# A change to a kernel

A Trainium2 kernel in raw Bass. Each change is traced through the code before it is run; then its result is given, and at the end why.

## The inputs

From the reference program:

~~~python
kernel_name = 'mk_macaron_d1_jaxref_r8_5b4eb3'
~~~

The reference program's inputs, by name, type and shape:

~~~text
L0_attn_u: float32 [8, 512, 128]
L0_attn_W_in: float32 [296, 128]
L0_attn_conv_w: float32 [160, 1, 4]
L0_attn_conv_b: float32 [160]
L0_attn_dt_bias: float32 [8]
L0_attn_A_log: float32 [8]
L0_attn_Dskip: float32 [8]
L0_attn_ln_w: float32 [256]
L0_attn_ln_b: float32 [256]
L0_attn_W_out: float32 [128, 256]
L0_ffn_router_w: float32 [128, 8]
L0_ffn_router_b: float32 [8]
L0_ffn_routed_w1: float32 [8, 128, 64]
L0_ffn_routed_w3: float32 [8, 128, 64]
L0_ffn_routed_w2: float32 [8, 64, 128]
L0_ffn_shared_w1: float32 [2, 128, 64]
L0_ffn_shared_w3: float32 [2, 128, 64]
L0_ffn_shared_w2: float32 [2, 64, 128]
~~~

## The kernel

This version passes the check below. Parts that the changes do not touch are left out, as marked.

~~~python
import concourse.bass as bass
from concourse import mybir
from contextlib import ExitStack
F32 = mybir.dt.float32
F32R = mybir.dt.float32r
BF16 = mybir.dt.bfloat16
ALU = mybir.AluOpType
ACT = mybir.ActivationFunctionType
AX = mybir.AxisListType
P = 128
B, L, D = 8, 512, 128
SEQ_TILES = L // P
# ... lines 13 to 16 left out
HEADS, HDIM, STATE, TAPS = 8, 16, 16, 4
CHUNK = 32
BLOCKS = P // CHUNK
CHUNKS = L // CHUNK
HALF = HEADS * HDIM
# ... lines 22 to 26 left out
        self.engine, self.sem, self.base, self.most, self.n = engine, sem, base, most, 0
    def mark(self, instruction):
        self.n += 1
        instruction.then_inc(self.sem, 1)
    def ready(self):
        if self.n:
            self.engine.wait_ge(self.sem, self.base + self.n)
    def link(self, instruction):
        self.mark(instruction)
        self.ready()
# ... lines 37 to 40 left out
def split_mm(pe, out, w_hi, w_lo, x_hi, x_lo, start, stop):
    pe.matmul(out, w_hi, x_hi, start=start, stop=False)
    pe.matmul(out, w_hi, x_lo, start=False, stop=False)
    return pe.matmul(out, w_lo, x_hi, start=False, stop=stop)
# ... lines 45 to 48 left out
class Norm:
    def __init__(self, nc, R, ctx, tag):
        def sb(name, shape):
            return [ctx.enter_context(nc.sbuf_tensor(f"{tag}_{name}{p}", shape, F32)) for p in range(2)]
# ... lines 53 to 57 left out
        self.own, self.ve_ready, self.rstd_ready, self.xn_ready = (
            ctx.enter_context(nc.semaphore(f"{tag}_{n}")) for n in ("norm_own", "ve_ready", "rstd_ready", "xn_ready"))
# ... lines 60 to 68 left out
    def moments(self, dve, s, p, tiles=range(SEQ_TILES)):
        for t in tiles:
            if t == 0:
                dve.wait_ge(self.own, s * 2 + 1)
                settle(dve, self.settled)
            i = dve.bn_aggr(self.mv[p][:, t, 0:2], self.stats_of[:, t, :])
            if t == SEQ_TILES - 1:
                i.then_inc(self.own, 1)
    def variance(self, dve, s, p):
        dve.wait_ge(self.own, s * 2 + 2)
        dve.tensor_reduce(self.ve[p][:, :], self.mv[p][:, :, 1:3], AX.X, ALU.add).then_inc(self.ve_ready, 1)
    def power(self, pool, s, p):
        pool.wait_ge(self.ve_ready, s + 1)
        pool.tensor_tensor(self.rstd[p][:, :], self.ve[p][:, :], self.mhalf, ALU.pow).then_inc(self.rstd_ready, 1)
        pool.tensor_scalar(self.nmean[p][:, :], self.mv[p][:, :, 0], -1.0, None, ALU.mult).then_inc(self.rstd_ready, 1)
        pool.wait_ge(self.rstd_ready, s * 3 + 2)
        pool.tensor_tensor(self.shift[p][:, :], self.nmean[p][:, :], self.rstd[p][:, :], ALU.mult).then_inc(self.rstd_ready, 1)
# ... lines 86 to 93 left out
    def scaled(self, act, s, p, tiles=range(SEQ_TILES)):
        for t in tiles:
            if t == 0:
                act.wait_ge(self.rstd_ready, s * 3 + 3)
            i = act.activation(self.xn[p][:, t:t + 1, :], self.x(s, t), ACT.Identity, bias=self.shift[p][:, t:t + 1],
                               scale=self.rstd[p][:, t:t + 1])
            if t == SEQ_TILES - 1:
                i.then_inc(self.xn_ready, 1)
# ... lines 102 to 105 left out
class Gates:
    OPS = 18
    def __init__(self, routing, dve, s, p, bank):
        self.r, self.dve, self.s, self.p, self.bank = routing, dve, s, p, bank
        self.own = Own(dve, routing.gate_own, s * self.OPS, self.OPS)
# ... lines 111 to 126 left out
    def mark(self, k):
        self.chain(lambda: self.dve.tensor_tensor(self.r.one[:, :, k, :], self.r.key[:, :, :], over_experts(self.r.km[:, :]), ALU.is_equal))
# ... lines 129 to 151 left out
class Routing:
    def __init__(self, nc, R, ctx, tag, norm):
        def sb(name, shape, dt=F32):
            return ctx.enter_context(nc.sbuf_tensor(f"{tag}_{name}", shape, dt))
        self.R, self.norm = R, norm
        self.xh = [sb(f"xh{p}", [P, L], F32R) for p in range(2)]
        self.xl = [sb(f"xl{p}", [P, L], F32R) for p in range(2)]
        self.biased, self.eq = sb("biased", [P, SEQ_TILES, E]), sb("eq", [P, SEQ_TILES, E])
# ... lines 160 to 172 left out
    def x_turn(self, pe, s, p, bank):
        pe.wait_ge(self.norm.xn_ready, s + 1)
        for t in range(SEQ_TILES):
            i = pe.transpose(bank[:, t * P:(t + 1) * P], self.norm.xn[p][:, t, :], self.R["ident"])
        i.then_inc(self.xT_ready, 1)
    def x_high(self, act, s, p, bank):
        act.wait_ge(self.xT_ready, s + 1)
        act.activation(self.xh[p][:, :], bank[:, :], ACT.Copy).then_inc(self.xh_ready, 1)
# ... lines 181 to 183 left out
    def router(self, pe, s, p, bank):
        pe.wait_ge(self.xl_ready, s + 1)
        for t in range(SEQ_TILES):
            tile = slice(t * P, (t + 1) * P)
            out = bank[:, t * 2 * E:(t + 1) * 2 * E]
            pe.matmul(out, self.xh[p][:, tile], self.R["rw_parts"][:, :], start=(t == 0), stop=False, skip_group_check=True)
            i = pe.matmul(out, self.xl[p][:, tile], self.R["rw_parts"][:, :], start=False, stop=True, skip_group_check=True)
        i.then_inc(self.logits_ready, 1)
# ... lines 192 to 198 left out
class Ffn:
# ... lines 200 to 202 left out
        self.R, self.X, self.norm, self.routing, self.tiles = R, R["X"], norm, routing, tiles
        self.PT, self.PS, self.PB, self.PD = (R["bank"][k] for k in banks[0:4])
        self.PG, self.PU = ([R["bank"][k] for k in banks[4:8:2]], [R["bank"][k] for k in banks[5:8:2]])
        self.gTp_ready, self.gT_ready = sem("gTp_ready"), sem("gT_ready")
        self.up_ready, self.sil_ready, self.prod_ready = sem("up_ready"), sem("sil_ready"), sem("prod_ready")
        self.bc_ready, self.h_ready, self.hh_ready, self.hl_ready = (
            sem("bc_ready"), sem("h_ready"), sem("hh_ready"), sem("hl_ready"))
# ... lines 210 to 227 left out
        def sb(name, shape, dt=F32):
            return ctx.enter_context(nc.sbuf_tensor(f"ffn_{name}", shape, dt))
# ... lines 230 to 249 left out
    def gpsimd(self, pool):
        h, hh, hl, norm, routing = self.tiles.h, self.tiles.hh, self.tiles.hl, self.norm, self.routing
# ... lines 252 to 254 left out
        def step(s, p):
# ... lines 256 to 263 left out
        o.low_part, o.step = low_part, step
        return o
    def scalar(self, act):
        gT, sil, h, hh, oT = (self.tiles.gT, self.tiles.sil, self.tiles.h, self.tiles.hh, self.tiles.oT)
        norm, routing, CREDIT, chunk, buf = self.norm, self.routing, self.CREDIT, self.chunk, self.buf
# ... lines 269 to 287 left out
        def step(s, p):
# ... lines 289 to 304 left out
        o.gates_out, o.silu, o.high_part, o.out_copy, o.step = gates_out, silu, high_part, out_copy, step
        return o
    def vector(self, dve):
        sil, pr, h, hh, hl = self.tiles.sil, self.tiles.pr, self.tiles.h, self.tiles.hh, self.tiles.hl
        norm, routing, CREDIT, chunk, buf = self.norm, self.routing, self.CREDIT, self.chunk, self.buf
# ... lines 310 to 332 left out
        def step(s, p, first=False):
# ... lines 334 to 368 left out
        o.product, o.gated, o.residual, o.last_low, o.step = product, gated, residual, last_low, step
        return o
    def tensor(self, pe):
        R, gT, hh, hl, oT = self.R, self.tiles.gT, self.tiles.hh, self.tiles.hl, self.tiles.oT
        xh, xl, spots, ident = self.routing.xh, self.routing.xl, self.routing.spots, self.R["ident"]
        routing, CREDIT, chunk, buf = self.routing, self.CREDIT, self.chunk, self.buf
        PT, PS, PB, PD, PG, PU = self.PT, self.PS, self.PB, self.PD, self.PG, self.PU
# ... lines 376 to 417 left out
        def step(s, p):
# ... lines 419 to 445 left out
CORE_COLUMNS = P + 2 * SEQ_TILES + 2 * E
def constants():
    import numpy as np
    row = np.arange(P)
    made = {"ident": np.eye(P),
            "mhalf": np.full((P, SEQ_TILES), -0.5),
            "euler": np.full((P, SEQ_TILES), np.exp(1.0)),
            "order": np.tile(E - np.arange(E), (P, 1)),
# ... lines 454 to 456 left out
    made |= {
# ... lines 458 to 460 left out
        "own_block": block[:, None] == np.arange(BLOCKS),
        "causal": inner[:, None] <= np.arange(CHUNK),
        "causal_block": same & (inner[:, None] <= inner),
# ... lines 464 to 469 stand in the diff
    for name, a in made.items():
        CONSTANTS[name] = (at, a.shape[1])
        at += a.shape[1]
    return np.ascontiguousarray(np.concatenate([a.astype(np.float32) for a in made.values()], axis=1))
def allocate(nc, R, ins, ctx):
    def sb(name, shape, dt=F32):
        return ctx.enter_context(nc.sbuf_tensor(name, shape, dt))
# ... lines 477 to 481 left out
        R[name] = R["const"][:, at:at + n]
# ... lines 483 to 486 left out
        R[name] = sb(name, shape, dt)
    R["spots"] = [sb(f"spots{p}", [P, SEQ_TILES, P]) for p in range(2)]
    R["bank"] = [ctx.enter_context(nc.psum_tensor(f"bank{k}", [P, 512], F32)) for k in range(8)]
def R_ZERO(R, n=1):
    return R["X"][:, TILES, 0:n]
class Loading:
    def __init__(self, nc, R, ins, ctx):
        NU = PAIRS * P
        self.R, self.ins = R, ins
        self.wg, self.wu, self.wd, self.wd_half = (
            ctx.enter_context(nc.sbuf_tensor(f"{n}_in", [P, NU], F32)) for n in ("wg", "wu", "wd", "wd_half"))
        (self.core_in, self.router_in, self.bias_in, self.zeros_ready, self.wg_in, self.wu_in, self.wd_in, self.hi_ready, self.halved,
         self.router_split, self.up_split, self.down_split, self.gates_spreader, self.router_high) = (
            ctx.enter_context(nc.semaphore(n)) for n in (
# ... lines 501 to 507 left out
    def sync(self, sp):
        self.load_x(sp, 0)
        self.load_x(sp, 1)
        for w, which, loaded in ((self.wg, "w1", self.wg_in), (self.wu, "w3", self.wu_in)):
            v = w[:, :].rearrange("p (e h) -> p e h", h=H)
            sp.dma_start(v[:, 0:SHARED, :], self.ins[f"L0_ffn_shared_{which}"].rearrange("e d h -> d e h")).then_inc(loaded, 16)
            sp.dma_start(v[:, SHARED:, :], self.ins[f"L0_ffn_routed_{which}"].rearrange("e d h -> d e h")).then_inc(loaded, 16)
        v = self.wd[:, :].rearrange("p (j d) -> p j d", d=D)
        sp.dma_start(v[:, 0:1, :], self.ins["L0_ffn_shared_w2"].rearrange("(j e) h d -> (e h) j d", e=2)).then_inc(self.wd_in, 16)
        sp.dma_start(v[:, 1:, :], self.ins["L0_ffn_routed_w2"].rearrange("(j e) h d -> (e h) j d", e=2)).then_inc(self.wd_in, 16)
        for s in range(2, B):
            self.load_x(sp, s)
    def scalar_loads(self, act):
        R, ins = self.R, self.ins
# ... lines 522 to 543 left out
        R = self.R
# ... lines 545 to 554 left out
    def vector_up(self, dve, n):
        name, src = (("wg", self.wg), ("wu", self.wu))[n]
# ... lines 557 to 563 left out
class MambaWeights:
    def __init__(self, nc, R, ins, ctx):
        def sb(name, shape, dt=F32):
            R[name] = ctx.enter_context(nc.sbuf_tensor(name, shape, dt))
            return R[name]
        def tmp(name, shape, dt=F32):
            return ctx.enter_context(nc.sbuf_tensor(name, shape, dt))
        def sems(names):
# ... lines 572 to 578 stand in the diff
        sb("wo_y", [P, D])
        sb("out_bias", [P, D])
# ... lines 581 to 584 left out
        sb("after_r", [P, P], F32R)
        sb("cb_x", [P, 1])
# ... lines 587 to 593 stand in the diff
        self.lnw, self.lnb = tmp("lnw", [P, 2]), tmp("lnb", [P, 2])
        self.alog, self.dskip, self.dcol8 = tmp("alog", [P, HEADS]), tmp("dskip", [P, HEADS]), tmp("dcol8", [P, HEADS])
        (self.cleared, self.rows_in, self.small, self.own_skip, self.turned, self.high_parts, self.dt_split, self.raw_ready,
         self.wo_ready, self.mean_ready, self.wo_z_ready, self.z_turned, self.rate_exp, self.weights_ready, self.rate_ready,
         self.conv_split, self.taps_ready, self.centred) = sems(
            "cleared rows_in small own_skip turned high_parts dt_split "
            "raw_ready wo_ready mean_ready wo_z_ready z_turned rate_exp weights_ready rate_ready conv_split taps_ready centred")
        bk = R["bank"]
# ... lines 602 to 609 stand in the diff
        R, ins = self.R, self.ins
        W_in, conv_w, conv_b = ins["L0_attn_W_in"], ins["L0_attn_conv_w"], ins["L0_attn_conv_b"]
        B0, C0, DT0 = 2 * HALF, 2 * HALF + STATE, 2 * HALF + 2 * STATE
        def col(v):
            return v.rearrange("(p o) -> p o", o=1)
        def row(v):
            return v.rearrange("(o e) -> o e", o=1).to_broadcast([P, HEADS])
        loads = [(R["const"][:, CORE_COLUMNS:], ins["constants"][:, CORE_COLUMNS:]),
# ... lines 618 to 636 stand in the diff
            sp.dma_start(dst, src).then_inc(self.small, 16)
    def scalar_taps(self, act):
# ... lines 639 to 645 stand in the diff
        R = self.R
        dve.wait_ge(self.small, self.loads[1])
# ... lines 648 to 651 left out
    def scalar_rate(self, act):
        act.wait_ge(self.small, self.loads[1])
# ... lines 654 to 660 stand in the diff
    def scalar_dt(self, act):
        act.wait_ge(self.turned, 3)
        act.activation(self.R["wdt_parts"][:, 0:HEADS], self.dt_bank[:, 0:HEADS], ACT.Copy).then_inc(self.high_parts, 1)
    def scalar_z(self, act):
        act.wait_ge(self.z_turned, 1)
        act.activation(self.R["wz_hi"][:, :], self.z_bank[:, 2 * D:4 * D], ACT.Copy).then_inc(self.high_parts, 1)
    def vector_rate(self, dve):
        R = self.R
# ... lines 669 to 671 left out
        dve.tensor_tensor(R["own_rate"][:, :, :],
                          R["decay_rate"][:, :].rearrange("p (o h) -> p o h", o=1).to_broadcast([P, BLOCKS, HEADS]),
                          R["own_block"].rearrange("p (c o) -> p c o", o=1).to_broadcast([P, BLOCKS, HEADS]), ALU.mult)\
# ... lines 675 to 681 stand in the diff
        dve.tensor_tensor(self.R["wx_lo"][:, :], self.x_bank[:, :], self.R["wx_hi"][:, :], ALU.subtract)\
            .then_inc(self.conv_split, 1)
    def vector_dt(self, dve):
        dve.wait_ge(self.high_parts, 3)
        dve.tensor_tensor(self.R["wdt_parts"][:, HEADS:2 * HEADS], self.dt_bank[:, 0:HEADS],
                          self.R["wdt_parts"][:, 0:HEADS], ALU.subtract).then_inc(self.dt_split, 1)
    def vector_raw(self, dve):
        dve.tensor_copy(self.wo_raw[:, :], self.wo_bank[:, D:3 * D]).then_inc(self.raw_ready, 1)
# ... lines 690 to 695 left out
    def vector_centre(self, dve):
        dve.wait_ge(self.mean_ready, 1)
        dve.tensor_tensor(self.wo_z[:, :], self.wo[:, D:2 * D], self.mean_bank[:, 0:D], ALU.subtract).then_inc(self.wo_z_ready, 1)
        dve.tensor_tensor(self.R["wo_y"][:, :], self.wo[:, 0:D], self.mean_bank[:, 0:D], ALU.subtract)
        dve.tensor_copy(self.R["out_bias"][:, :], self.mean_bank[:, D:2 * D]).then_inc(self.centred, 1)
    def vector_z(self, dve):
        dve.wait_ge(self.high_parts, 4)
        dve.tensor_tensor(self.R["wz_lo"][:, :], self.z_bank[:, 2 * D:4 * D], self.R["wz_hi"][:, :], ALU.subtract)\
# ... lines 704 to 712 stand in the diff
        i.then_inc(self.turned, 1)
    def turn_rest(self, pe):
        ident = self.R["ident"]
# ... lines 716 to 719 left out
        i.then_inc(self.turned, 1)
# ... lines 721 to 729 left out
    def z_to_output(self, pe):
        pe.wait_ge(self.wo_z_ready, 1)
        pe.matmul(self.z_bank[:, 3 * D:4 * D], self.rz[:, :], self.wo_z[:, :], start=True, stop=True).then_inc(self.z_turned, 1)
class MambaSignals:
    def __init__(self, nc, ctx):
# ... lines 735 to 743 stand in the diff
    @staticmethod
    def start(engine, made):
        for one in made:
            engine.sem_inc(one, 1)
def mamba_stage(nc, R, ctx, signals, norm, loading):
    X, bk = R["X"], R["bank"]
    def sb(name, shape, dt=F32):
        return ctx.enter_context(nc.sbuf_tensor(f"m_{name}", shape, dt))
    def sems(names):
        return [ctx.enter_context(nc.semaphore(f"m_{n}")) for n in names.split()]
    TH = SEQ_TILES * HEADS
    NC = BLOCKS * STATE
    PAD = TAPS - 1
    xn, xn_ready = norm.xn, norm.xn_ready
    xh = [sb(f"xh{p}", [P, PAD + L], F32R) for p in range(2)]
    xl = [sb(f"xl{p}", [P, PAD + L], F32R) for p in range(2)]
    raw, neg, u, v, w, q, pos = (sb(n, [P, TH]) for n in ("raw", "neg", "u", "v", "w", "q", "pos"))
    dt = [sb(f"dt{p}", [P, TH]) for p in range(2)]
    at, at_own = sb("at", [P, TH]), sb("at_own", [P, BLOCKS, TH])
    ecd = [sb(f"ecd{p}", [P, 2 * TH]) for p in range(2)]
    amask, aB = sb("amask", [P, P]), sb("aB", [P, CHUNKS * HGROUPS])
# ... lines 765 to 770 stand in the diff
    a_parts = [sb(f"a_{k}", [P, CHUNKS * HGROUPS], F32R) for k in ("hi", "lo")]
    Rg = [[sb(f"Rg{g}{k}", [P, CHUNKS, CHUNK], F32R) for k in ("hi", "lo")] for g in range(HGROUPS)]
    Eg = [rows[:, 0:L] for rows in (loading.wg, loading.wu)]
# ... lines 774 to 781 left out
    PS = bk[1]
    PXT, PX, PBT, PST = bk[3], bk[3], bk[3], bk[3]
    PSTT, PYO, PBC, PGR = bk[4], bk[4], bk[4], bk[4]
# ... lines 785 to 796 stand in the diff
    own_time, own_out, own_decay, own_parts, pads_cleared, xb_cleared = sems(
        "own_time own_out own_decay own_parts pads_cleared xb_cleared")
    TIME_OPS, OUT_OPS = 15, 2
    def now(engine, *which):
        s, which = which[-1], which[:-1]
        for one in which:
            engine.wait_ge(one, s + 2)
    def before(engine, *which):
        s, which = which[-1], which[:-1]
        for one in which:
            engine.wait_ge(one, s + 1)
    def tiles(a, n=D):
        return a[:, :].rearrange("p (t d) -> p t d", d=n)
    def tile(t):
        return slice(t * P, (t + 1) * P)
    def spread_block(c, b):
# ... lines 813 to 823 stand in the diff
        def out_power(s):
            now(pool, ve2_ready, s)
            pool.tensor_tensor(rstd2[:, :], ve2[:, :], R["mhalf"], ALU.pow).then_inc(rstd2_ready, 1)
        def spread_decays(s):
# ... lines 828 to 831 left out
            pool.tensor_tensor(a_parts[1][:, :], aB[:, :], a_parts[0][:, :], ALU.subtract).then_inc(own_parts, 1)
# ... lines 833 to 842 left out
        def add_bias(s):
            pool.wait_ge(xn_ready, s + 1)
            seq = X[:, bass.ds(s * SEQ_TILES, SEQ_TILES), :]
            pool.tensor_tensor(seq, seq, R["out_bias"][:, :].rearrange("p (o d) -> p o d", o=1)
                               .to_broadcast([P, SEQ_TILES, D]), ALU.add).then_inc(bias_added, 1)
        def c_masked(s):
            now(pool, cb_ready, s)
            before(pool, yoff_ready, s)
            pool.tensor_tensor(tiles(Cm, P), tiles(Cc, P),
                               R["own_chunk"][0:NC, :].rearrange("p (o l) -> p o l", o=1)
                               .to_broadcast([NC, SEQ_TILES, P]), ALU.mult).then_inc(cm_ready, 1)
        def states(s):
            now(pool, scan_done, s)
            before(pool, stt_ready, s)
            settle(pool, R["settled"])
# ... lines 858 to 866 stand in the diff
        o = Ops()
        o.clear, o.out_power, o.spread_decays, o.add_bias, o.states, o.c_masked, o.step = (
            clear, out_power, spread_decays, add_bias, states, c_masked, step)
        return o
    def scalar(act):
        def x_high(s, p, bank=PXT):
            now(act, xT_ready, s)
            act.activation(xh[p][:, PAD:], bank[:, :], ACT.Copy).then_inc(xh_ready, 1)
        def dt_exp(s):
            now(act, neg_ready, s)
            act.activation(u[:, :], neg[:, :], ACT.Exp).then_inc(exp_ready, 1)
        def decays(s, p):
            now(act, total_ready, s)
            act.activation(ecd[p][:, :], PS[:, SUM0:SUM0 + 2 * TH], ACT.Exp).then_inc(decay_ready, 1)
        def carries(s):
            before(act, scan_done, s)
            act.activation(carry[:, :, 1:], PS[:, 257:256 + CHUNKS].rearrange("p (o c) -> p o c", o=1)
                           .to_broadcast([P, STATE, CHUNKS - 1]), ACT.Exp).then_inc(carry_ready, 1)
        def states_copy(s):
            now(act, stt_ready, s)
            before(act, yoff_ready, s)
            act.activation(STs[:, :], PSTT[0:NC, :], ACT.Copy).then_inc(states_copied, 1)
        def y_copy(s):
            now(act, yt_ready, s)
            before(act, o_ready, s)
            act.activation(yT[:, :], PYT[:, :], ACT.Copy).then_inc(yT_ready, 1)
        def x_out(s, bank=PX):
            now(act, x_ready, s)
            before(act, y_ready, s)
            act.activation(xc[:, :], bank[:, :], ACT.Silu, bias=R["cb_x"][:, 0:1]).then_inc(xc_ready, 1)
# ... lines 897 to 902 stand in the diff
            act.activation(Cc[:, :], PBC[0:NC, :], ACT.Silu, bias=R["cb_bc"][0:NC, 0:1])
            act.activation(Bc[:, :], PBC[NC:NC + STATE, :], ACT.Silu, bias=R["cb_bc"][NC:NC + STATE, 0:1])\
                .then_inc(cb_ready, 1)
        def exps(s):
# ... lines 907 to 910 left out
        def spread_x(s, blocks=range(BLOCKS), last=BLOCKS - 1):
# ... lines 912 to 914 left out
            for c in blocks:
                for b in range(BLOCKS):
                    dst, src = spread_block(c, b)
                    i = act.activation(dst, src, ACT.Copy)
            if blocks[-1] == last:
                i.then_inc(xb_ready, 1)
        def cleared():
            act.wait_ge(xb_cleared, 1)
# ... lines 923 to 942 stand in the diff
            return a[:, at:at + TH].rearrange("p (h o) -> p h o", o=1).to_broadcast([P, TH, HDIM])
        def per_head(a):
            return a[:, :].rearrange("p (h o) -> p h o", o=HDIM)
        def x_low(s, p, bank=PXT):
            now(dve, xh_ready, s)
            dve.tensor_tensor(xl[p][:, PAD:], bank[:, :], xh[p][:, PAD:], ALU.subtract).then_inc(xl_ready, 1)
        class TimeSteps:
# ... lines 950 to 956 left out
            def row(self, a):
                return a[:, :].rearrange("p (o h) -> p o h", o=1).to_broadcast([P, SEQ_TILES, HEADS])
            def biased(self):
                now(dve, dt_ready, self.s)
                return dve.tensor_tensor(self.th(v), self.part(1), self.row(R["dt_bias"]), ALU.add)
            def raw(self):
                return dve.tensor_tensor(self.th(raw), self.part(0), self.th(v), ALU.add)
            def negative(self):
                return dve.scalar_tensor_tensor(neg[:, :], raw[:, :], -1.0, raw[:, :], ALU.mult, ALU.min)\
                    .then_inc(neg_ready, 1)
            def positive(self):
                dve.tensor_scalar(pos[:, :], raw[:, :], 0.0, None, ALU.max)
            def plus_two(self):
                now(dve, exp_ready, self.s)
                return dve.tensor_scalar(v[:, :], u[:, :], 2.0, None, ALU.add)
            def inverse(self):
                return dve.reciprocal(w[:, :], v[:, :])
            def ratio(self):
                return dve.tensor_tensor(v[:, :], u[:, :], w[:, :], ALU.mult)
            def square(self):
                return dve.tensor_tensor(w[:, :], v[:, :], v[:, :], ALU.mult)
            def term(self, k):
                if k == len(ARTANH) - 1:
                    return dve.tensor_scalar(q[:, :], w[:, :], ARTANH[k], None, ALU.mult)
                return dve.scalar_tensor_tensor(q[:, :], q[:, :], ARTANH[k], w[:, :] if k else v[:, :], ALU.add, ALU.mult)
# ... lines 982 to 1019 left out
        def y_moments(s, t):
# ... lines 1021 to 1027 left out
        def y_variance(s):
# ... lines 1029 to 1085 left out
        def scan(s):
# ... lines 1087 to 1089 left out
            dve.tensor_tensor_scan(after_chunk[:, :, :].rearrange("p n c -> p (n c)"),
                                   carry[:, :, :].rearrange("p n c -> p (n c)"), PST[:, 0:STATE * CHUNKS],
                                   0.0, ALU.mult, ALU.add).then_inc(scan_done, 1)
        def time_lines(g, s, p, back):
            def apart(i, work, *args):
                g.own.mark(i)
                if work in (y_moments, y_variance):
                    if back:
                        work(s - 1, *args)
# ... lines 1099 to 1116 stand in the diff
        def masked_product(s, g):
            if g == 0:
                now(dve, g_spread, s)
# ... lines 1120 to 1122 left out
        def spread_x(s, c):
            now(dve, xdt_ready, s)
            settle(dve, R["settled"])
            for b in range(BLOCKS):
                dst, src = spread_block(c, b)
                dve.tensor_copy(dst, src)
        def begin_times(s, p, bank=PS):
# ... lines 1130 to 1135 left out
        def first_time_lines(g):
            def apart(i, work, *args):
                g.own.mark(i)
                if work:
                    work(*args)
                g.own.ready()
# ... lines 1142 to 1153 left out
            apart(g.softplus(), None)
            g.decay()
            g.own.close()
# ... lines 1157 to 1173 stand in the diff
            residual(s - 1)
            xdt_product(s, p)
# ... lines 1176 to 1190 left out
    def tensor(pe):
# ... lines 1192 to 1195 left out
        def x_turn(s, p, bank=PXT):
            pe.wait_ge(xn_ready, s + 1)
            four(lambda t: bank[:, tile(t)], lambda t: xn[p][:, t, :], R["ident"], xT_ready)
        def times(s, p, bank=PS):
            now(pe, xl_ready, s)
            if bank is PS:
                before(pe, carry_ready, s)
                before(pe, ab_ready, s)
            for t in range(SEQ_TILES):
                out, tt = bank[:, t * 2 * HEADS:(t + 1) * 2 * HEADS], slice(PAD + t * P, PAD + (t + 1) * P)
                pe.matmul(out, xh[p][:, tt], R["wdt_parts"][:, :], start=(t == 0), stop=False, skip_group_check=True)
                i = pe.matmul(out, xl[p][:, tt], R["wdt_parts"][:, :], start=False, stop=True, skip_group_check=True)
            i.then_inc(dt_ready, 1)
        def sums(s):
# ... lines 1210 to 1214 left out
        def totals(s):
# ... lines 1216 to 1218 left out
        def conv(out, w, p, done, taps=range(TAPS)):
            for k in taps:
                i = split_mm(pe, out, R[f"{w}_hi"][:, tile(k)], R[f"{w}_lo"][:, tile(k)], xh[p][:, k:k + L],
                             xl[p][:, k:k + L], k == 0, k == TAPS - 1)
            if k == TAPS - 1:
                i.then_inc(done, 1)
# ... lines 1225 to 1229 left out
        def segments(s, first):
# ... lines 1231 to 1237 left out
        def states_turn(s):
# ... lines 1239 to 1244 left out
        def states_out(s):
# ... lines 1246 to 1250 left out
        def y_turn(s):
            now(pe, yz_ready, s)
            four(lambda t: PYT[:, tile(t)], lambda t: y[:, tile(t)], R["ident"], yt_ready)
        def output(s):
# ... lines 1255 to 1260 left out
        def z_and_output(s, p, ts):
# ... lines 1262 to 1271 left out
        def xc_turn(s):
            now(pe, xc_ready, s)
            four(lambda t: PXCT[:, tile(t)], lambda t: xc[:, tile(t)], R["ident"], xt_ready)
# ... lines 1275 to 1297 left out
                pe.matmul(PY[:, tile(t)], xskip[:, tile(t)], R["ident"], start=(t == 0), stop=False, is_transpose=True,
                          skip_group_check=True)
        def own_part(s, groups=range(HGROUPS)):
            if groups[0] == 0:
                now(pe, xb_ready, s)
            for g in groups:
                now(pe, (m0_ready, m1_ready)[g], s)
                for t in range(SEQ_TILES):
                    for c in range(BLOCKS):
                        at_col = t * P + g * BLOCKS * HDIM
                        i = pe.matmul(PY[c * CHUNK:(c + 1) * CHUNK, at_col:at_col + BLOCKS * HDIM],
                                      Mg[g][:, c, t, :], XB[:, t, c, g, :], start=False, stop=True,
                                      skip_group_check=True)
            if groups[-1] == HGROUPS - 1:
# ... lines 1312 to 1319 stand in the diff
            before(pe, yo_ready, s)
        def wait_scan(s):
            before(pe, scan_done, s)
# ... lines 1323 to 1334 left out
            now(pe, neg_ready, s)
        def wait_low(s):
# ... lines 1337 to 1376 stand in the diff
    norm1, norm_m, norm2 = ffn1.norm, mamba.norm, ffn2.norm
    last = B - 1
# ... lines 1379 to 1429 left out
def scalar_program(act, ffn1, mamba, ffn2, loading, weights, signals):
    f1, m, f2 = ffn1.scalar(act), mamba.scalar(act), ffn2.scalar(act)
    norm1, norm_m, norm2 = ffn1.norm, mamba.norm, ffn2.norm
    last = B - 1
# ... lines 1434 to 1475 left out
    norm_m.scaled(act, 1, 1, [0, 1])
    f1.high_part(last, 3)
    norm_m.scaled(act, 1, 1, [2, 3])
# ... lines 1479 to 1499 stand in the diff
    m.carries(last)
    m.states_copy(last - 1)
    m.exps(last)
    norm2.scaled(act, 0, 0)
# ... lines 1504 to 1511 stand in the diff
    f2.silu(0, 0, 0)
    m.y_copy(last)
# ... lines 1514 to 1543 left out
    last = B - 1
# ... lines 1545 to 1754 left out
def tensor_program(pe, ffn1, mamba, ffn2, loading, weights, signals):
    f1, m, f2 = ffn1.tensor(pe), mamba.tensor(pe), ffn2.tensor(pe)
    r1, r2 = ffn1.routing, ffn2.routing
    last = B - 1
# ... lines 1759 to 1809 left out
    pe.wait_ge(weights.raw_ready, 1)
# ... lines 1811 to 1832 stand in the diff
    pe.wait_ge(weights.weights_ready, 1)
    m.z_and_output(0, 0, range(SEQ_TILES))
    m.groups(0)
    m.wait_masked(0)
# ... lines 1837 to 1844 stand in the diff
    m.states_turn(last - 1)
    m.segments(last, False)
    m.states_out(last - 1)
    m.conv_x(last, 1)
    m.wait_exps(last, 1)
    m.y_turn(last - 1)
# ... lines 1851 to 1863 stand in the diff
    m.chunk_parts(last)
    m.own_part(last)
    m.states_turn(last)
# ... lines 1867 to 1909 left out
def program(nc, ins, out):
    with ExitStack() as ctx:
        R = {"all_phases": ctx}
# ... lines 1913 to 1916 left out
        signals = MambaSignals(nc, ctx)
        tiles = Ffn.tiles_of(nc, ctx)
        ffn1 = Ffn(nc, "ffn1", R, ctx, tiles, (0, 1, 2, 3, 4, 5, 6, 7), norms[0], routings[0])
        ffn2 = Ffn(nc, "ffn2", R, ctx, tiles, (5, 0, 7, 2, 6, 3, 1, 4), norms[2], routings[1])
        mamba = mamba_stage(nc, R, ctx, signals, norms[1], loading)
        with nc.Block() as block:
            @block.sync
# ... lines 1924 to 1929 stand in the diff
                gpsimd_program(pool, ffn1, mamba, ffn2, loading, weights, signals)
# ... lines 1931 to 1939 left out
def kernel(**inputs):
# ... lines 1941 to 1946 left out
    ins = {name: nc.dram_tensor(name, a.shape, mybir.dt.from_np(a.dtype), kind="ExternalInput").ap()
# ... lines 1948 to 1951 left out
~~~

## The check

Each version is built for the chip and then run in the instruction-level simulator with its race detector on. The run must end, and the outputs must be finite and agree with the reference within bounds. A version can fail by a data race, a semaphore race, a deadlock, NaN or inf, wrong values, a read of memory that it has not written, or a refusal by the build. The simulator fills memory that was never written with NaN and refuses most reads of bytes that still belong to an earlier tile.

## Change 1, to the kernel above

~~~diff
--- before.py
+++ after.py
@@ -464,6 +464,8 @@
         "own_tile": np.kron(row[:, None] // HEADS == np.arange(SEQ_TILES), np.ones((1, BLOCKS))),
         "own_head": row[:, None] % HEADS == row // HDIM,
         "own_chunk": row[:, None] // STATE == block,
+        "sum_taps": (row[:, None] % (2 * STATE) == np.where(row < BLOCKS * STATE, STATE + row % STATE, row % STATE))
+                    [:, 0:(BLOCKS + 1) * STATE],
         "head_of": row[:, None] // HDIM == np.arange(HEADS)}
     at = 0
     assert tuple(made)[:len(CORE)] == CORE
@@ -572,7 +574,7 @@
             return [ctx.enter_context(nc.semaphore(n)) for n in names.split()]
         self.R, self.ins = R, ins
         W = TAPS * P
-        for name, n in (("wz", P + D), ("wx", W), ("wbc", W)):
+        for name, n in (("wz", P + D), ("wx", W), ("wbc", P)):
             sb(f"{name}_hi", [P, n], F32R)
             sb(f"{name}_lo", [P, n], F32R)
         sb("wdt_parts", [P, 2 * HEADS], F32R)
@@ -587,7 +589,7 @@
         sb("cb_bc", [P, 1])
         self.rz, self.rx, self.rbc, self.rdt = tmp("rz", [P, D]), tmp("rx", [P, D]), tmp("rbc", [P, D]), tmp("rdt", [HEADS, D])
         self.cw_x, self.cw_bc = tmp("cw_x", [P, TAPS]), tmp("cw_bc", [P, TAPS])
-        self.tx, self.tbc = tmp("tx", [P, TAPS, D]), tmp("tbc", [P, TAPS, D])
+        self.tx, self.tbc = tmp("tx", [P, TAPS, D]), tmp("tbc", [P, D])
         self.wo_rows, self.wo_raw, self.wo, self.wo_z = (
             tmp("wo_rows", [P, 2 * D]), tmp("wo_raw", [P, 2 * D]), tmp("wo", [P, 2 * D]), tmp("wo_z", [P, D]))
         self.share, self.lnb_cols = tmp("share", [P, P]), tmp("lnb_cols", [P, 2, P])
@@ -602,8 +604,6 @@
         self.bc_bank, self.x_bank, self.wo_bank, self.dt_bank = bk[0], bk[1], bk[1], bk[1]
         self.mean_bank, self.z_bank = bk[6], bk[7]
     def clear(self, dve):
-        dve.memset(self.rbc[:, :], 0.0).then_inc(self.cleared, 1)
-        dve.memset(self.cw_bc[:, :], 0.0).then_inc(self.cleared, 1)
         dve.memset(self.R["cb_bc"][:, :], 0.0).then_inc(self.cleared, 1)
         dve.memset(self.share[:, :], 1.0 / (2 * HALF))
     def sync(self, sp):
@@ -618,19 +618,21 @@
                  (self.wo_rows[:, :], ins["L0_attn_W_out"]), (self.rz[:, :], W_in[0:HALF, :]),
                  (self.rx[:, :], W_in[HALF:2 * HALF, :]), (self.rdt[:, :], W_in[DT0:DT0 + HEADS, :]),
                  (self.cw_x[:, :], conv_w[0:HALF, 0, :]), (R["cb_x"][:, :], col(conv_b[0:HALF]))]
+        for k in range(TAPS):
+            rows = slice(k * 2 * STATE, (k + 1) * 2 * STATE)
+            loads += [(self.rbc[rows, :], W_in[B0:B0 + 2 * STATE, :]),
+                      (self.cw_bc[rows, :], conv_w[HALF:HALF + 2 * STATE, 0, :])]
         for r in range(BLOCKS + 1):
             src = C0 if r < BLOCKS else B0
             rows = slice(r * STATE, (r + 1) * STATE)
-            loads += [(self.rbc[rows, :], W_in[src:src + STATE, :]),
-                      (self.cw_bc[rows, :], conv_w[src - HALF:src - HALF + STATE, 0, :]),
-                      (R["cb_bc"][rows, :], col(conv_b[src - HALF:src - HALF + STATE]))]
+            loads += [(R["cb_bc"][rows, :], col(conv_b[src - HALF:src - HALF + STATE]))]
         small = [(self.alog[:, :], row(ins["L0_attn_A_log"])), (self.dskip[:, :], row(ins["L0_attn_Dskip"])),
                  (R["dt_bias"][:, :], row(ins["L0_attn_dt_bias"]))]
         for j in range(2):
             small += [(self.lnw[:, j:j + 1], col(ins["L0_attn_ln_w"][j * P:(j + 1) * P])),
                       (self.lnb[:, j:j + 1], col(ins["L0_attn_ln_b"][j * P:(j + 1) * P]))]
         self.loads = 16 * len(loads), 16 * len(small)
-        sp.wait_ge(self.cleared, 3)
+        sp.wait_ge(self.cleared, 1)
         for dst, src in loads:
             sp.dma_start(dst, src).then_inc(self.rows_in, 16)
         for dst, src in small:
@@ -639,7 +641,8 @@
         act.wait_ge(self.rows_in, self.loads[0])
         act.activation(self.R["after_r"][:, :], self.R["after"], ACT.Copy)
         for t in range(TAPS):
-            act.activation(self.tbc[:, t, :], self.rbc[:, :], ACT.Identity, scale=self.cw_bc[:, t:t + 1])
+            rows = slice(t * 2 * STATE, (t + 1) * 2 * STATE)
+            act.activation(self.tbc[rows, :], self.rbc[rows, :], ACT.Identity, scale=self.cw_bc[rows, t:t + 1])
             i = act.activation(self.tx[:, t, :], self.rx[:, :], ACT.Identity, scale=self.cw_x[:, t:t + 1])
         i.then_inc(self.taps_ready, 1)
     def vector_skip(self, dve):
@@ -654,7 +657,7 @@
         act.activation(self.alog[:, :], self.alog[:, :], ACT.Exp).then_inc(self.rate_exp, 1)
     def scalar_bc(self, act):
         act.wait_ge(self.turned, 1)
-        act.activation(self.R["wbc_hi"][:, :], self.bc_bank[:, :], ACT.Copy).then_inc(self.high_parts, 1)
+        act.activation(self.R["wbc_hi"][:, :], self.bc_bank[:, 0:P], ACT.Copy).then_inc(self.high_parts, 1)
     def scalar_x(self, act):
         act.wait_ge(self.turned, 2)
         act.activation(self.R["wx_hi"][:, :], self.x_bank[:, :], ACT.Copy).then_inc(self.high_parts, 1)
@@ -675,7 +678,7 @@
             .then_inc(self.rate_ready, 1)
     def vector_bc(self, dve):
         dve.wait_ge(self.high_parts, 1)
-        dve.tensor_tensor(self.R["wbc_lo"][:, :], self.bc_bank[:, :], self.R["wbc_hi"][:, :], ALU.subtract)\
+        dve.tensor_tensor(self.R["wbc_lo"][:, :], self.bc_bank[:, 0:P], self.R["wbc_hi"][:, :], ALU.subtract)\
             .then_inc(self.conv_split, 1)
     def vector_x(self, dve):
         dve.wait_ge(self.high_parts, 2)
@@ -704,9 +707,7 @@
             .then_inc(self.weights_ready, 1)
     def turn_bc(self, pe):
         pe.wait_ge(self.taps_ready, 1)
-        for t in range(TAPS):
-            i = pe.transpose(self.bc_bank[:, t * P:(t + 1) * P], self.tbc[:, t, :], self.R["ident"])
-        i.then_inc(self.turned, 1)
+        pe.transpose(self.bc_bank[:, 0:P], self.tbc[:, :], self.R["ident"]).then_inc(self.turned, 1)
     def turn_x(self, pe):
         for t in range(TAPS):
             i = pe.transpose(self.x_bank[:, t * P:(t + 1) * P], self.tx[:, t, :], self.R["ident"])
@@ -735,9 +736,9 @@
         def sems(names):
             return [ctx.enter_context(nc.semaphore(f"m_{n}")) for n in names.split()]
         self.tensor = sems("xT_ready dt_ready cum_ready total_ready z_ready x_ready bc_ready xt_ready bt_ready g_ready "
-                           "g_spread seg0_ready seg1_ready y_ready st_ready stt_ready yoff_ready yt_ready o_ready")
+                           "g_spread seg0_ready seg1_ready y_ready st_ready stt_ready yoff_ready yt_ready o_ready taps_made")
         self.scalar = sems("xh_ready exp_ready decay_ready carry_ready xc_ready cb_ready e0_ready e1_ready "
-                           "states_copied xb_ready yT_ready xskip_ready")
+                           "states_copied xb_ready yT_ready xskip_ready taps_copied")
         self.vector = sems("xl_ready neg_ready at_ready ab_ready totx_ready xdt_ready xdec_ready bm_ready "
                            "gm_ready m0_ready m1_ready scan_done yo_ready yz_ready ve2_ready zstats_done x_done")
         self.gpsimd = sems("r0_ready r1_ready cm_ready rstd2_ready bias_added state_ready")
@@ -765,6 +766,8 @@
     totX = sb("totX", [TH, CHUNKS])
     carry = sb("carry", [P, STATE, CHUNKS])
     xc, Cc, Bc = sb("xc", [P, L]), sb("Cc", [NC, L]), sb("Bc", [STATE, L])
+    taps, moved = sb("taps", [P, L]), sb("moved", [P, L])
+    (taps_moved,) = sems("taps_moved")
     xdt, xdec, xskip = sb("xdt", [P, L]), sb("xdec", [P, L]), sb("xskip", [P, L])
     XB = sb("XB", [P, SEQ_TILES, BLOCKS, HGROUPS, BLOCKS * HDIM])
     Bm, Gm = sb("Bm", [P, SEQ_TILES, BLOCKS, STATE]), sb("Gm", [P, SEQ_TILES, P])
@@ -785,12 +788,12 @@
     PY = bk[5]
     PSEG = [bk[6], bk[7]]
     PYT = bk[7]
-    PXCT, PG = bk[6], bk[6]
+    PXCT, PG, PTAPS = bk[6], bk[6], bk[6]
     SUM0, BT0 = 2 * TH, STATE * CHUNKS
     (xT_ready, dt_ready, cum_ready, total_ready, z_ready, x_ready, bc_ready, xt_ready, bt_ready, g_ready, g_spread,
-     seg0_ready, seg1_ready, y_ready, st_ready, stt_ready, yoff_ready, yt_ready, o_ready) = signals.tensor
+     seg0_ready, seg1_ready, y_ready, st_ready, stt_ready, yoff_ready, yt_ready, o_ready, taps_made) = signals.tensor
     (xh_ready, exp_ready, decay_ready, carry_ready, xc_ready, cb_ready, e0_ready, e1_ready, states_copied,
-     xb_ready, yT_ready, xskip_ready) = signals.scalar
+     xb_ready, yT_ready, xskip_ready, taps_copied) = signals.scalar
     (xl_ready, neg_ready, at_ready, ab_ready, totx_ready, xdt_ready, xdec_ready, bm_ready, gm_ready,
      m0_ready, m1_ready, scan_done, yo_ready, yz_ready, ve2_ready, zstats_done, x_done) = signals.vector
     r0_ready, r1_ready, cm_ready, rstd2_ready, bias_added, state_ready = signals.gpsimd
@@ -813,11 +816,19 @@
         src = xdt[c * CHUNK:(c + 1) * CHUNK, :].rearrange("p (t g b k) -> p t g b k", t=SEQ_TILES, g=HGROUPS,
                                                           b=BLOCKS)[:, :, :, b, :]
         return XB[b * CHUNK:(b + 1) * CHUNK, :, c, :, b * HDIM:(b + 1) * HDIM], src
+    def sync(sp):
+        for s in range(B):
+            now(sp, taps_copied, s)
+            before(sp, bc_ready, s)
+            for k in range(TAPS):
+                rows = slice(k * 2 * STATE, (k + 1) * 2 * STATE)
+                sp.dma_start(moved[rows, PAD - k:], taps[rows, 0:L - PAD + k]).then_inc(taps_moved, 16)
     def gpsimd(pool):
         def clear():
             for p in range(2):
                 pool.memset(xh[p][:, 0:PAD].bitcast(F32), 0.0)
                 pool.memset(xl[p][:, 0:PAD].bitcast(F32), 0.0)
+            pool.memset(moved[:, 0:PAD], 0.0)
             pool.memset(carry[:, :, 0:1], 0.0)
             pool.memset(state[:, 0:1, :], 0.0).then_inc(pads_cleared, 1)
             pool.memset(XB[:, :, :, :, :], 0.0).then_inc(xb_cleared, 1)
@@ -858,9 +869,9 @@
             pool.tensor_copy(state[:, 1:, :],
                              after_chunk[:, :, 0:CHUNKS - 1].rearrange("p n c -> p c n")).then_inc(state_ready, 1)
         def step(s, p):
+            norm.power(pool, s + 2, p)
             add_bias(s)
             out_power(s - 1)
-            norm.power(pool, s + 2, p)
             c_masked(s)
             spread_decays(s + 1)
             states(s)
@@ -897,6 +908,11 @@
         def x_skip(s):
             now(act, xc_ready, s)
             act.activation(xskip[:, :], xc[:, :], ACT.Identity, scale=R["skip"][:, 0:1]).then_inc(xskip_ready, 1)
+        def taps_copy(s, bank=PTAPS):
+            now(act, taps_made, s)
+            if not isinstance(s, int) or s:
+                act.wait_ge(taps_moved, s * TAPS * 16)
+            act.activation(taps[:, :], bank[:, :], ACT.Copy).then_inc(taps_copied, 1)
         def bc_out(s):
             now(act, bc_ready, s)
             before(act, cm_ready, s)
@@ -923,20 +939,21 @@
         def step(s, p):
             decays(s, p)
             carries(s)
+            x_high(s + 1, 1 - p)
             states_copy(s - 1)
-            x_high(s + 1, 1 - p)
             exps(s)
             dt_exp(s + 1)
+            taps_copy(s + 1)
+            norm.scaled(act, s + 2, p)
+            y_copy(s - 1)
             x_out(s)
-            y_copy(s - 1)
+            bc_out(s)
             x_skip(s)
-            bc_out(s)
             spread_x(s)
-            norm.scaled(act, s + 2, p)
         o = Ops()
         (o.x_high, o.dt_exp, o.decays, o.carries, o.states_copy, o.y_copy, o.x_out, o.x_skip, o.bc_out, o.exps, o.spread_x,
-         o.cleared, o.step) = (x_high, dt_exp, decays, carries, states_copy, y_copy, x_out, x_skip, bc_out, exps, spread_x,
-                               cleared, step)
+         o.cleared, o.taps_copy, o.step) = (x_high, dt_exp, decays, carries, states_copy, y_copy, x_out, x_skip, bc_out, exps,
+                                            spread_x, cleared, taps_copy, step)
         return o
     def vector(dve):
         def heads(a, at):
@@ -1099,18 +1116,14 @@
                 elif work:
                     work(dve, s + 2, p, *args)
                 g.own.ready()
-            apart(g.plus_two(), norm.moments, [0])
-            apart(g.inverse(), norm.moments, [1])
-            apart(g.ratio(), y_moments, 0)
-            apart(g.square(), y_moments, 1)
-            apart(g.term(7), y_moments, 2)
-            apart(g.term(6), y_moments, 3)
-            apart(g.term(5), norm.moments, [2])
-            apart(g.term(4), y_variance)
-            apart(g.term(3), norm.moments, [3])
-            apart(g.term(2), None)
-            apart(g.term(1), norm.variance)
-            apart(g.term(0), None)
+            apart(g.plus_two(), y_moments, 0)
+            apart(g.inverse(), y_moments, 1)
+            apart(g.ratio(), y_moments, 2)
+            apart(g.square(), y_moments, 3)
+            apart(g.term(7), None)
+            apart(g.term(6), y_variance)
+            for k in range(5, -1, -1):
+                apart(g.term(k), None)
             apart(g.softplus(), None)
             g.decay()
             g.own.close()
@@ -1157,17 +1170,18 @@
         def step(s, p):
             x_low(s + 1, 1 - p)
             norm.stats(dve, s + 2)
+            norm.moments(dve, s + 2, p)
+            g = TimeSteps(s + 1, 1 - p)
+            g.own.mark(g.biased())
+            norm.variance(dve, s + 2, p)
+            g.own.ready()
+            g.own.link(g.raw())
+            g.negative()
+            g.positive()
             states_part(s - 1, 1 - p)
             y_sum(s - 1)
-            g = TimeSteps(s + 1, 1 - p)
-            g.own.mark(g.biased())
             y_stats(s - 1, 0)
-            g.own.ready()
-            g.own.mark(g.raw())
             y_stats(s - 1, 1)
-            g.own.ready()
-            g.negative()
-            g.positive()
             y_stats(s - 1, 2)
             y_stats(s - 1, 3)
             time_lines(g, s, p, True)
@@ -1312,8 +1326,16 @@
                 i.then_inc(y_ready, 1)
         def conv_x(s, p, taps=range(TAPS), bank=PX):
             conv(bank[:, :], "wx", p, x_ready, taps)
-        def conv_bc(s, p, taps=range(TAPS)):
-            conv(PBC[:, :], "wbc", p, bc_ready, taps)
+        def bc_taps(s, p, bank=PTAPS):
+            split_mm(pe, bank[:, :], R["wbc_hi"][:, :], R["wbc_lo"][:, :], xh[p][:, PAD:], xl[p][:, PAD:], True, True)\
+                .then_inc(taps_made, 1)
+        def bc_sum(s):
+            pe.wait_ge(taps_moved, s * TAPS * 16 + TAPS * 16)
+            pe.matmul(PBC[0:NC + STATE, :], R["sum_taps"], moved[:, :], start=True, stop=True).then_inc(bc_ready, 1)
+        def wait_taps(s):
+            now(pe, taps_copied, s)
+        def wait_state(s):
+            now(pe, scan_done, s)
         def wait_exps(s, g):
             now(pe, (e0_ready, e1_ready)[g], s)
         def wait_part(s):
@@ -1337,40 +1359,42 @@
             now(pe, xl_ready, s)
         def step(s, p):
             states_turn(s - 1)
-            wait_scan(s)
-            x_turn(s + 1, 1 - p)
             segments(s, False)
+            times(s + 1, 1 - p)
             states_out(s - 1)
-            times(s + 1, 1 - p)
-            conv_x(s, p)
+            wait_exps(s, 0)
+            bc_taps(s + 1, 1 - p)
+            conv_x(s, p, [0, 1])
             wait_exps(s, 1)
             y_turn(s - 1)
+            conv_x(s, p, [2, 3])
             wait_part(s)
-            conv_bc(s, p, [0, 1])
+            bc_sum(s)
             output(s - 1)
-            conv_bc(s, p, [2])
+            wait_taps(s + 1)
+            xc_turn(s)
             sums(s + 1)
-            conv_bc(s, p, [3])
-            wait_exps(s, 0)
-            xc_turn(s)
             z_and_output(s, p, [0, 1])
             groups(s)
             z_and_output(s, p, [2, 3])
             totals(s + 1)
             chunk_parts(s)
-            own_part(s)
+            own_part(s, [0])
+            wait_state(s)
+            x_turn(s + 2, p)
+            own_part(s, [1])
         o = Ops()
-        (o.x_turn, o.times, o.sums, o.totals, o.conv_x, o.conv_bc, o.segments, o.states_turn, o.states_out, o.y_turn, o.output,
+        (o.x_turn, o.times, o.sums, o.totals, o.conv_x, o.bc_taps, o.bc_sum, o.wait_taps, o.wait_state, o.segments, o.states_turn, o.states_out, o.y_turn, o.output,
          o.z_and_output, o.xc_turn, o.groups, o.chunk_parts, o.own_part, o.wait_exps, o.wait_part, o.wait_scan, o.wait_masked,
          o.wait_times_read, o.wait_done, o.wait_low, o.wait_pads, o.wait_xc, o.wait_raw,
          o.step) = (
-             x_turn, times, sums, totals, conv_x, conv_bc, segments, states_turn, states_out, y_turn, output, z_and_output,
+             x_turn, times, sums, totals, conv_x, bc_taps, bc_sum, wait_taps, wait_state, segments, states_turn, states_out, y_turn, output, z_and_output,
              xc_turn, groups, chunk_parts, own_part, wait_exps, wait_part, wait_scan, wait_masked, wait_times_read, wait_done,
              wait_low, wait_pads, wait_xc, wait_raw, step)
         return o
     stage = Ops()
-    stage.gpsimd, stage.scalar, stage.vector, stage.tensor, stage.norm, stage.decay_bank = (
-        gpsimd, scalar, vector, tensor, norm, PS)
+    stage.sync, stage.gpsimd, stage.scalar, stage.vector, stage.tensor, stage.norm, stage.decay_bank = (
+        sync, gpsimd, scalar, vector, tensor, norm, PS)
     return stage
 def gpsimd_program(pool, ffn1, mamba, ffn2, loading, weights, signals):
     f1, m, f2 = ffn1.gpsimd(pool), mamba.gpsimd(pool), ffn2.gpsimd(pool)
@@ -1479,21 +1503,23 @@
     f1.high_part(last, 4)
     m.dt_exp(0)
     weights.scalar_rate(act)
+    m.taps_copy(0, ffn1.PG[0])
     m.x_out(0, ffn1.PU[0])
     f1.out_copy(last)
     act.wait_ge(weights.own_skip, 2)
     m.x_skip(0)
     m.x_high(1, 1)
+    m.bc_out(0)
     weights.scalar_z(act)
     m.decays(0, 0)
     m.carries(0)
     m.dt_exp(1)
-    m.bc_out(0)
     m.cleared()
     m.spread_x(0, [0, 1])
     m.exps(0)
     m.spread_x(0, [2], 2)
     norm_m.scaled(act, 2, 0)
+    m.taps_copy(1)
     ffn2.begin_scalar(act)
     run_middle(act, m.step)
     m.decays(last, 1)
@@ -1504,8 +1530,8 @@
     m.x_out(last)
     m.y_copy(last - 1)
     ffn2.routing.x_high(act, 0, 0, mamba.decay_bank)
+    m.bc_out(last)
     m.x_skip(last)
-    m.bc_out(last)
     m.spread_x(last)
     norm2.scaled(act, 1, 1)
     m.states_copy(last)
@@ -1811,22 +1837,21 @@
     m.times(0, 0)
     m.wait_pads()
     m.conv_x(0, 0, [0, 1], ffn1.PU[0])
+    m.bc_taps(0, 0, ffn1.PG[0])
     f1.down(last, 2)
     f1.down(last, 3)
     m.conv_x(0, 0, [2, 3], ffn1.PU[0])
     f1.down(last, 4)
-    m.conv_bc(0, 0, [0])
     weights.centre(pe)
     f1.out_seen(last)
     m.x_turn(1, 1)
     m.sums(0)
-    m.conv_bc(0, 0, [1])
+    m.bc_sum(0)
     weights.z_to_output(pe)
     m.totals(0)
     f1.back(last)
     m.wait_xc(0)
     m.times(1, 1, ffn1.PU[0])
-    m.conv_bc(0, 0, [2, 3])
     pe.wait_ge(weights.centred, 1)
     m.xc_turn(0)
     f1.x_seen(last)
@@ -1837,8 +1862,12 @@
     m.segments(0, True)
     m.sums(1)
     m.chunk_parts(0)
+    m.wait_exps(0, 0)
+    m.bc_taps(1, 1)
     m.own_part(0, [0])
     m.totals(1)
+    m.wait_state(0)
+    m.x_turn(2, 0)
     m.own_part(0, [1])
     ffn2.begin_tensor(pe)
     run_middle(pe, m.step)
@@ -1851,13 +1880,11 @@
     m.wait_times_read(last)
     r2.x_turn(pe, 0, 0, mamba.decay_bank)
     m.wait_part(last)
-    m.conv_bc(last, 1, [0, 1])
+    m.bc_sum(last)
     m.output(last - 1)
-    m.conv_bc(last, 1, [2])
-    r2.router(pe, 0, 0, mamba.decay_bank)
-    m.conv_bc(last, 1, [3])
     m.wait_exps(last, 0)
     m.xc_turn(last)
+    r2.router(pe, 0, 0, mamba.decay_bank)
     m.z_and_output(last, 1, [0, 1])
     m.groups(last)
     m.z_and_output(last, 1, [2, 3])
@@ -1924,6 +1951,7 @@
             def _(sp):
                 loading.sync(sp)
                 weights.sync(sp)
+                mamba.sync(sp)
                 ffn2.store(sp, out.rearrange("b (t p) d -> b p t d", p=P))
             @block.gpsimd
             def _(pool):
~~~

### Trace

1. The hunks in order.
 - Constants: adds `sum_taps`, 128x80. `wbc_hi`/`wbc_lo` shrink from 512 to 128 columns, and `tbc` from 512 to 128.
 - `clear`: drops two memsets with their increments. The sync wait on `cleared` goes from 3 to 1. `rbc` and `cw_bc` are loaded as four 32-row blocks.
 - `scalar_taps`, `scalar_bc`, `vector_bc`, `turn_bc`: follow the new layout in bank 0.
 - Signals: `taps_made`, `taps_copied`, `taps_moved`. New SBUF tensors `taps` and `moved`; `PTAPS` is bank 6.
 - New `mamba.sync`: four DMAs per sequence. Pool gains one memset, and `power` moves first.
 - ACT: `taps_copy`, step reordered. DVE: moments and variance leave `time_lines` for the head of `step`.
 - PE: `bc_taps`, `bc_sum`, `wait_taps`, `wait_state`; `x_turn` moves to s+2. Prologue and epilogue follow.

2. Arithmetic of the new convolution. Row 32k+j of `tbc` is W_in row B0+j times tap k. Rows j<16 are B and j in 16..31 are C, since C0 = B0+16. After the transpose `wbc_hi` is [D,128], and the matmul gives [128,512] in one bank. The DMA for k=0 is `moved[0:32, 3:]` from `taps[0:32, 0:509]`; for k=3 it is `moved[96:128, 0:]` from `taps[96:128, 0:512]`. Column l therefore holds x[l-3+k], the same shift as `xh[p][:, k:k+L]`. For column c<64 `sum_taps` picks row%32 = 16+c%16 (C four times), and for 64..79 it picks c%16 (B). `bc_out` reads `PBC[0:64]` and `PBC[64:80]`. The values match.

3. Are all bytes written? `rbc` and `cw_bc` are filled on rows 0..127 by 4x32 rows, so their memsets are not needed. `cb_bc` keeps its memset, which carries the one `cleared` increment, and its five loads follow that wait. `moved[:, 0:PAD]` is cleared by Pool before the state memset that increments `pads_cleared`. PE runs `m.wait_pads()` before `bc_taps(0)`; ACT waits `taps_made` and SP waits `taps_copied`. The clear therefore precedes the DMAs, including those that rewrite part of columns 0..2. `sum_taps` rides in the constants load counted in `rows_in`, which `scalar_taps` waits for; the chain to `bc_sum` passes through it.

4. Space: minus 3072 B (`wbc`), minus 1536 B (`tbc`), plus 4096 B (`taps`, `moved`), plus 320 B (constant). The net is minus 192 B per partition.

5. Operands. `bc_sum` is fp32 on both sides, K=128, M=80, N=512, one bank, with `start=True`. ACT slices begin at partitions 0, 32, 64, 96. The DMAs are SBUF to SBUF with partitions in dim 0. All are legal. The Trainium skill's PSUM page says the clear then covers partitions 0..95 of bank 4 rather than all 128; `bc_out` reads only 0..79.

6. `taps_moved` counts. Four DMAs give 64 per sequence. Can a later DMA fill an earlier wait? The skill's DMA page warns of exactly this for two DMAs in flight on one semaphore. `bc_sum(s)` waits 64(s+1), the full total. The s+1 DMAs need `taps_copied` for s+1, and that copy waits `taps_moved` >= 64(s+1). At s=0 the value is 64; at s=3, 256; at s=7, 512. No batch overlaps the next. `before(sp, bc_ready, s)` holds the rewrite of `moved` until `bc_sum(s-1)` has read it. Both close.

7. Bank 6 in a middle step, s=3. `segments(3)` writes it, ACT exps read it, `wait_exps(3,0)` precedes `bc_taps(4)`, ACT copies, and `wait_taps(4)` precedes `xc_turn(3)`. Inputs `xh`/`xl` for 4 are ready because `times(4)` waits `xl_ready` first. In the prologue, `wait_exps(0,0)` precedes `bc_taps(1,1)`. For s=0 bank 4 is `PG[0]`. `conv_x` already takes `PU[0]` at that point, the product that frees `PU[0]` follows the silu that reads `PG[0]`, and the `x_high` and `x_low` for sequence 0 are behind the `xl_ready` wait of `times(0, 0)`. The wait guarding `PU[0]` is left out, as is the exact `conv_split` wait.

8. Bank 3 and `x_turn(s+2)`. Is `PST` still being read? `wait_state(s)` is `now(scan_done)`, so the scan is over. The next writer, `conv_x(s+1)`, follows `times(s+2)`, which waits `xl_ready` and so both readers. `xh[p]` is rewritten only after `xT_ready` for s+2, after PE's last use of `xh[p]` for s. In step 6 `x_turn(8)` needs `xn_ready` 9; ACT's step already made `norm.scaled(8)`, so the wait is met, and nothing consumes the extra result.

9. Cycles in step s. ACT: `decays`, `carries`, `x_high(s+1)`, whose transpose PE made in the previous step. DVE: `x_low(s+1)`, stats, moments, variance; Pool takes `power(s+2)` first; ACT `scaled(s+2)` follows. PE: `segments`, `times`, `states_out`, `bc_taps`, `y_turn`, `bc_sum`. `states_copy(s-1)` now follows `x_high`, and `times` needs that `x_high`, so no loop forms. `y_copy(s-1)` precedes `x_out(s)` on ACT, while PE issues `y_turn` before `conv_x [2, 3]`. No cycle appears.

10. `Own` count: biased 1, raw 1, four, eight terms, softplus, which is 15 = `TIME_OPS`. `raw` is linked before `negative` reads it. Are `ve[p]` and `mv[p]` free? `x_low(s+1)` waits `xh_ready`, which follows `scaled(s+1)`, hence Pool's `power(s+1)` and the earlier `power(s)`. They are free. `variance` has its own wait, `s * 2 + 2`.

11. A remaining suspicion: `time_lines` has a `back` flag, and `step` passes True. Might an opening call outside `step` have carried moments and variance for sequence 2? If so `ve_ready` would stay short, `scaled(2,0)` would wait, and the run would hang. The body of `vector_program` and of `first_time_lines`, which has its own `apart` taking any work, are left out. The printed lines show no such call, so this stays open.

12. Epilogue: `bc_sum(last)` waits 512, supplied by `taps_copy(7)` in step 6. `router` moves behind `xc_turn`, still behind its own `xl_ready` wait. ACT reaches `x_out(last)` before either. This closes.

13. Weighing. Every printed new access is ordered. The riskiest is the DMA rewrite of `moved`, closed by `before(sp, bc_ready, s)` together with the `taps_moved` wait in `taps_copy`. The one open risk is a hang from moments lost outside `step`. The forecast is that it passes, with that hang as the main alternative.

Verdict before the run: it passes the check (chance of passing: 63 in 100).

### Result

The version failed with a data race.

~~~text
PsumBankConflict: PSUM bank conflict (core 0): PE WRITE(bank6) and the earlier Activation READ(bank6) both use PSUM bank 6, partitions 0-31, and nothing orders them: the earlier instruction is Activation instruction #198 and engine PE is only synchronized with Activation instructions through #197.
Prior Instruction I-1030 : ACT Activation wait:S[m_taps_moved]>=64 out=[dt.float32@m_taps_set:[[512, 128], [1, 512]]] in=[dt.float32@bank6_set:[[512, 128], [1, 512]], 0, 1, 0] func=ActivationFunctionType.Copy  update:S[m_taps_copied]++1
Current Instruction I-4223 :  PE Matmult wait:S[m_gm_ready]>=R[PE_tmp_4210] out=[dt.float32@bank6_set:[[512, 128], [1, 512]]] in=[dt.float32r@m_Rg0hi_set:[[512, 128], [1, 512]], dt.float32r@after_r_set:[[128, 128], [1, 128]]] start_tensor_calc=True stop_tensor_calc=False tile_size=(128, 128) tile_position=(0, 0) 
~~~

## Trying a fix

The Activation read waits `m_taps_moved` >= 64 = 1 * TAPS * 16 and writes `m_taps`, so it is `m.taps_copy(1)` in the opening. The PE write waits `m_gm_ready` >= a register and reads `Rg0hi` and `after_r`: it is likely the first matmul of `segments(1)` in `run_middle`. Change 1 added `m.bc_taps(1, 1)`, which fills bank 6 before the loop, but no PE wait for its copy. `x_turn(2, 0)` waits only for `norm_m.scaled(act, 2, 0)`, the work just before the copy, which fits #197 against #198. In `step`, `wait_taps(s + 1)` protects the next sequence's copy, never sequence 1's. PE needs `taps_copied` for sequence 1 before the loop. Waiting before `ffn2.begin_tensor(pe)` covers whatever follows; a wait inside `step` would repeat in every step.

~~~diff
--- before.py
+++ after.py
@@ -1870,4 +1870,5 @@
     m.x_turn(2, 0)
     m.own_part(0, [1])
+    m.wait_taps(1)
     ffn2.begin_tensor(pe)
     run_middle(pe, m.step)
~~~

`wait_taps(1)` waits `taps_copied` >= 3: the starting 1 plus the copies for 0 and 1. The second copy needs `bc_taps(1, 1)`, already issued, and 64 on `taps_moved`, supplied after the first copy, so no cycle appears. Later steps are covered by `wait_taps(s + 1)`, and bank 4 by `bc_sum(0)`. No space or count changes. The remaining risk is a second fault in the reordered steps or the epilogue, where many bodies are left out. Chance of passing: 77 in 100.

The patched version passed the check.

The run confirms that `m.wait_taps(1)` removes the conflict on bank 6 and that its count is met without a deadlock; the patched version was not run on a chip. The patch cures the fault. It gives up any overlap of the copy for sequence 1 with `ffn2.begin_tensor(pe)` and the `states_turn` that opens the first trip, and keeps the rest of the change. The bodies of `segments` and `run_middle` are left out, so that the PE write belongs to `segments(1)` is inferred from the operands and the register wait in the message.

## Why change 1 failed

The rule comes from the message and from the Trainium skill's PSUM page: two engines on one bank and quadrant must be ordered. Before the change the B and C convolution was summed by `conv_bc` straight into bank 4, so ACT had no tap copy to make from bank 6, and the waits of `segments` had no such reader to cover.

A chip is exposed too: the PSUM page reports an error and wrong data for an overlapping access, and a PE write that lands before the copy destroys taps of sequence 1. How often the two would overlap was not measured.

The trace in hindsight. Step 7 was incomplete. Its sentence "In the prologue, `wait_exps(0,0)` precedes `bc_taps(1,1)`" is true, but the step stopped there. That orders the earlier bank 6 reader against the new write, but leaves the new reader against the next write unasked. The middle trip was traced through `wait_taps(4)`, and the entry of the loop was not traced in the same way.

Step 13's "Every printed new access is ordered" is therefore false, the rewrite of `moved` was not the riskiest access, and the hang was not the one open risk.

The hang left open in step 11 is not in the patched version, which runs to its end with the same moments code. The byte sum, the 64 per sequence and the 15 `Own` operations recount correctly.

To carry over. When a new producer and reader of a shared PSUM bank enter a software-pipelined loop, follow the bank from the reader to the next writer across the prologue-to-loop boundary as well as inside the loop. A wait placed mid-step does not protect a copy issued before the first trip from a write that stands earlier in the step.
